# A change to a kernel

A Trainium2 kernel in Tile. Each change is traced through the code before it is run; then its result is given, and at the end why.

## The inputs

From the reference program:

~~~python
kernel_name = 'mk_prb_d1_jaxref_r2_24aaca'
_drawn_inputs = setup_inputs
def setup_inputs(seed: int=0):
    np.random.seed(seed)
    _w = jnp.asarray
    def _L0_attn_setup():
        import jax, jax.numpy as jnp
        import numpy as np
        EMB = 512
        HEADS = 16
        HEAD_DIM = EMB // HEADS
        key = jax.random.key(seed)
        ks = jax.random.split(key, 5)
        B, N = (2, 1024)
        x = jax.random.normal(ks[0], (B, N, EMB), dtype=jnp.float32)
        lim_qkv = 1.0 / np.sqrt(EMB)
        qkv_w = jax.random.uniform(ks[1], (3 * EMB, EMB), minval=-lim_qkv, maxval=lim_qkv, dtype=jnp.float32)
        qkv_b = jax.random.uniform(ks[2], (3 * EMB,), minval=-lim_qkv, maxval=lim_qkv, dtype=jnp.float32)
        proj_w = jax.random.uniform(ks[3], (EMB, EMB), minval=-lim_qkv, maxval=lim_qkv, dtype=jnp.float32)
        proj_b = jax.random.uniform(ks[4], (EMB,), minval=-lim_qkv, maxval=lim_qkv, dtype=jnp.float32)
        return {'x': x, 'qkv_w': qkv_w, 'qkv_b': qkv_b, 'proj_w': proj_w, 'proj_b': proj_b}
    _L0_attn_in = _L0_attn_setup()
    def _L0_ffn_setup():
        import jax, jax.numpy as jnp
        import numpy as np
        TOP_K = 2
        key = jax.random.key(seed)
        ks = jax.random.split(key, 6)
        B, S, D, E = (8, 2048, 512, 8)
        s = 1.0 / np.sqrt(D)
        return {'x': jax.random.normal(ks[0], (B, S, D), dtype=jnp.float32), 'Wr': jax.random.normal(ks[1], (D, E), dtype=jnp.float32) * s, 'br': jnp.zeros((E,), dtype=jnp.float32), 'W1': jax.random.normal(ks[2], (E, D, D), dtype=jnp.float32) * s, 'b1': jnp.zeros((E, D), dtype=jnp.float32), 'W2': jax.random.normal(ks[3], (E, D, D), dtype=jnp.float32) * s, 'b2': jnp.zeros((E, D), dtype=jnp.float32)}
    _L0_ffn_in = _L0_ffn_setup()
    _d = {'L0_attn_x': _L0_attn_in['x'], 'L0_attn_qkv_w': _L0_attn_in['qkv_w'], 'L0_attn_qkv_b': _L0_attn_in['qkv_b'], 'L0_attn_proj_w': _L0_attn_in['proj_w'], 'L0_attn_proj_b': _L0_attn_in['proj_b'], 'L0_ffn_Wr': _L0_ffn_in['Wr'], 'L0_ffn_br': _L0_ffn_in['br'], 'L0_ffn_W1': _L0_ffn_in['W1'], 'L0_ffn_b1': _L0_ffn_in['b1'], 'L0_ffn_W2': _L0_ffn_in['W2'], 'L0_ffn_b2': _L0_ffn_in['b2']}
    _x0 = _d['L0_attn_x']
    _d['L0_attn_x'] = jax.random.normal(jax.random.fold_in(jax.random.key(seed), 1), (4, 2048, 512), dtype=_x0.dtype)
    del _x0
    return _d
def setup_inputs(seed=0):
    import zlib
    import numpy as np
    out = dict(_drawn_inputs(seed))
    spreads = {'L0_ffn_br': (0.0, 0.1), 'L0_ffn_b1': (0.0, 0.1), 'L0_ffn_b2': (0.0, 0.1)}
    factors = {'L0_attn_qkv_w': 3.531, 'L0_attn_qkv_b': 4.175, 'L0_attn_proj_b': 3.037}
    for name, (base, spread) in spreads.items():
        noise = np.random.default_rng([zlib.crc32(name.encode()), seed]).standard_normal(out[name].shape)
        drawn = base * np.exp(spread * noise) if base else spread * noise
        out[name] = jnp.asarray(drawn.astype(out[name].dtype))
    for name, factor in factors.items():
        out[name] = (out[name] * factor).astype(out[name].dtype)
    return out
~~~

## The kernel

This version passes the check below. Lines that stand in the diff are not repeated here, as marked.

~~~python
from contextlib import ExitStack
import concourse.bass as bass
import concourse.tile as tile
from concourse import mybir
from concourse.bass import ds, ts
# ... lines 6 to 11 stand in the diff
AX = mybir.AxisListType
SP = mybir.EngineType.SP
P = 128
HEADS = 16
HD = 32
GH = P // HD
# ... lines 18 to 23 stand in the diff
    tc: tile.TileContext,
    x: bass.AP,
    qkv_wT: bass.AP,
    qkv_bT: bass.AP,
    v_b: bass.AP,
    proj_wT: bass.AP,
    proj_b: bass.AP,
    Wr: bass.AP,
    br: bass.AP,
    W1: bass.AP,
    b1T: bass.AP,
    W2: bass.AP,
    b2: bass.AP,
    out: bass.AP,
):
    nc = tc.nc
    B, N, D = x.shape
    E = Wr.shape[1]
    DC = D // P
    NT = N // P
    NCH = N // CH
# ... lines 45 to 344 stand in the diff
    d = np.asarray(i["L0_attn_proj_b"]).shape[0]
    return {
        "x": i["L0_attn_x"],
        "qkv_wT": np.asarray(i["L0_attn_qkv_w"]).T,
        "qkv_bT": qkv_b.reshape(-1, P).T,
        "v_b": qkv_b[2 * d :].reshape(1, -1),
        "proj_wT": np.asarray(i["L0_attn_proj_w"]).T,
        "proj_b": np.asarray(i["L0_attn_proj_b"]).reshape(1, -1),
        "Wr": i["L0_ffn_Wr"],
        "br": np.asarray(i["L0_ffn_br"]).reshape(1, -1),
        "W1": i["L0_ffn_W1"],
        "b1T": b1.reshape(b1.shape[0], -1, P).transpose(0, 2, 1),
        "W2": i["L0_ffn_W2"],
        "b2": i["L0_ffn_b2"],
    }
def kernel(**inputs):
    import numpy as _np
    import concourse.bacc as _bacc
    import concourse.tile as _tile
    from concourse import mybir as _mybir
    from concourse.bass_utils import run_bass_kernel_spmd as _run
    nc = _bacc.Bacc("TRN2", target_bir_lowering=False, num_devices=1)
    arrays, args = {}, []
    for name, a in _laid_out(inputs).items():
        a = _np.ascontiguousarray(a)
        arrays[f"in_{name}_dram"] = a
        args.append(nc.dram_tensor(f"in_{name}_dram", a.shape, _mybir.dt.from_np(a.dtype), kind="ExternalInput").ap())
    shape = arrays["in_x_dram"].shape
    args.append(nc.dram_tensor("out_0_dram", shape, _mybir.dt.from_np(_np.dtype("float32")), kind="ExternalOutput").ap())
    with _tile.TileContext(nc) as tc:
        block_kernel(tc, *args)
    r = _run(nc, [arrays], core_ids=[0])
    return r.results[0]["out_0_dram"]
~~~

## The check

Each version is built for the chip and then run in the instruction-level simulator with its race detector on. The run must end, and the outputs must be finite and agree with the reference within bounds. A version can fail by a data race, a semaphore race, a deadlock, NaN or inf, wrong values, a read of memory that it has not written, or a refusal by the build. The simulator fills memory that was never written with NaN and refuses most reads of bytes that still belong to an earlier tile. Tile gives a tile its slot at its first write; tiles of one tag take their slots in the order in which the code first writes them, while other ready work may be reordered; a deadlock over slots is found when the kernel is built. The race detector takes semaphore waits and drains, with what follows from them, as order. Queue order serves between TensorE's matmuls and transposes, except in the row-tile case below; on another engine it does not order a compute instruction's write after an earlier compute instruction's read, whatever the distance. It also counts as data races, when nothing orders them, two engines on one PSUM bank and 32-partition quadrant, reads included; two matmuls from different row tiles of one tiling mode into one bank and quadrant; and two Pool instructions in which different Q7 cores both read or both write the same 16 partitions, the cores being counted from each operand's start partition. A wait on an engine's compute instruction covers its earlier compute instructions. Most reads of SBUF or PSUM bytes last written under another tensor's name are refused, padding included.

## Change 1, to the kernel above

~~~diff
--- before.py
+++ after.py
@@ -6,6 +6,7 @@
 from concourse.masks import make_identity
 from concourse._compat import with_exitstack
 F32 = mybir.dt.float32
+BF16 = mybir.dt.bfloat16
 U32 = mybir.dt.uint32
 AF = mybir.ActivationFunctionType
 ALU = mybir.AluOpType
@@ -18,6 +19,108 @@
 TOP_K = 2
 EPS = 1e-5
 CH = 512
+AHEAD = 6
+WARN = 4
+class Plan:
+    def __init__(self, B, DC, NCH, NT, TPC):
+        self.per_group = NCH * NT
+        self.per_seq = DC * self.per_group
+        self.units = B * self.per_seq
+        self.lead = NT + AHEAD
+        self.items = {}
+        self.extra = {}
+        self.uses = []
+        self.first_load = {}
+        slots = list(range(-self.lead, 0)) + list(range(1, self.units, 2))
+        fixed = {}
+        for G in range(1, B * DC):
+            base = (G - 1) * self.per_group
+            b, g = divmod(G, DC)
+            for c in range(NCH):
+                for n, kind in enumerate(("k", "v", "q")):
+                    fixed[base + 2 * (6 + 4 * c + n) + 1] = (kind, b, g, c)
+        for b in range(1, B):
+            q1 = (b - 1) * self.per_seq + self.per_group
+            q2 = q1 + self.per_group
+            for n in range(NT):
+                self.extra.setdefault(q1 + 2 * (16 + n) + 1, []).append(("stats", b, n))
+                self.extra.setdefault(q2 + 2 * (1 + n) + 1, []).append(("normal", b, n))
+                self.extra.setdefault(q2 + 2 * (2 + n) + 1, []).append(("turn", b, n))
+            self.extra.setdefault(q2 + 1, []).append(("root", b, 0))
+            for c in range(NCH):
+                self.first_load[("xf", (b, c))] = self.first_load[("xq", (b, c))] = (
+                    q2 + 2 * (2 + TPC * c + TPC - 1) + 1 + 2
+                )
+        ffn = []
+        for b in range(B):
+            t0 = slots[0] if b == 0 else self.first_load[("xf", (b, 0))] + WARN
+            for c in range(NCH):
+                part = [("w1", b, c, k, f) for k in range(TOP_K) for f in range(DC)]
+                part += [("w2", b, c, k, i) for k in range(TOP_K) for i in range(TPC)]
+                ffn.append((t0, part))
+        proj = []
+        for b in range(B):
+            for qc in range(NCH):
+                if b == B - 1 and qc >= NCH - 2:
+                    continue
+                done = (b + 1) * self.per_seq - self.per_group + NT * (qc + 1) + 14
+                self.first_load[("xl", ("at", b, qc))] = done + 1
+                proj.append((done + 1 + WARN, [("proj", b, qc, i) for i in range(TPC)]))
+        current = []
+        for s in slots:
+            if s in fixed:
+                self.items[s] = [fixed.pop(s)]
+                continue
+            if not current:
+                for queue in (proj, ffn):
+                    if queue and queue[0][0] <= s:
+                        current = queue.pop(0)[1]
+                        break
+            if current:
+                self.items[s] = [current.pop(0)]
+        assert not fixed and not proj and not ffn and not current, (proj, ffn, current)
+        for s in slots:
+            for it in self.items.get(s, []):
+                for tag, key in self.needs(it):
+                    self.uses.append((s, tag, key))
+            for kind, b, n in self.extra.get(s, []):
+                if kind in ("stats", "normal"):
+                    self.uses.append((s, "xl", (kind, b, n // TPC)))
+        self.uses.append((self.units, "wb", ("proj",)))
+        for s, tag, key in self.uses:
+            if tag == "prow":
+                self.first_load[tag, key] = 0
+    @staticmethod
+    def needs(item):
+        kind, b = item[:2]
+        if kind in "kqv":
+            g, c = item[2:]
+            return [("xq", (b, c)), ("w" + kind, g)]
+        if kind == "w1":
+            c, k, f = item[2:]
+            return [("xf", (b, c)), ("w1", (b, k, f))]
+        if kind == "w2":
+            c, k, i = item[2:]
+            return [("wb", ("w2", b, k)), ("row", (b, c, i))]
+        qc, i = item[2:]
+        return [("xl", ("at", b, qc)), ("wb", ("proj",)), ("prow", (b, qc, i))]
+    def loads(self, bufs, start):
+        live, last = {}, {}
+        out = {}
+        for s, tag, key in self.uses:
+            tiles = live.setdefault(tag, [])
+            if key not in [t[0] for t in tiles]:
+                free = start
+                if len(tiles) == bufs[tag]:
+                    free = tiles.pop(0)[1]
+                at = max(free, s - 2 * WARN, start, self.first_load.get((tag, key), start))
+                assert at < s, (s, tag, key, at, free)
+                out.setdefault(at, []).append((s, tag, key))
+                tiles.append([key, s])
+            for t in tiles:
+                if t[0] == key:
+                    t[1] = s + 2 if tag in ("row", "prow") else s
+        return {at: sorted(v, key=lambda e: e[0]) for at, v in out.items()}
 @with_exitstack
 def block_kernel(
     ctx: ExitStack,
@@ -45,300 +148,474 @@
     TPC = CH // P
     SCALE = float(HD) ** -0.5
     PSUM = bass.MemoryType.PSUM
+    plan = Plan(B, DC, NCH, NT, TPC)
+    LEAD = plan.lead
+    ctx.enter_context(tc.manual_schedule())
     const = ctx.enter_context(tc.tile_pool(name="const", bufs=1))
-    expert = ctx.enter_context(tc.tile_pool(name="expert", bufs=1))
-    xnt_pool = ctx.enter_context(tc.tile_pool(name="xnt", bufs=NCH))
-    att_pool = ctx.enter_context(tc.tile_pool(name="att", bufs=DC))
-    work = ctx.enter_context(tc.tile_pool(name="work", bufs=5))
+    kv_pool = ctx.enter_context(tc.tile_pool(name="kv", bufs=2 * NCH))
     p_pool = ctx.enter_context(tc.tile_pool(name="p", bufs=4))
-    rows = ctx.enter_context(tc.tile_pool(name="rows", bufs=3))
-    shifts = ctx.enter_context(tc.tile_pool(name="shifts", bufs=2))
-    small = ctx.enter_context(tc.tile_pool(name="small", bufs=4))
-    ps = ctx.enter_context(tc.tile_pool(name="ps", bufs=3, space=PSUM))
-    ps_acc = ctx.enter_context(tc.tile_pool(name="ps_acc", bufs=1, space=PSUM))
-    def big(name):
-        return ps.tile([P, 2, CH], F32, tag="big", name=name)
+    pair = ctx.enter_context(tc.tile_pool(name="pair", bufs=2))
+    stream = ctx.enter_context(tc.tile_pool(name="stream", bufs=1))
+    small = ctx.enter_context(tc.tile_pool(name="small", bufs=2))
+    ps_s = ctx.enter_context(tc.tile_pool(name="ps_s", bufs=4, space=PSUM))
+    ps_m = ctx.enter_context(tc.tile_pool(name="ps_m", bufs=2, space=PSUM))
+    def bank(name):
+        return ps_s.tile([P, CH], F32, tag="bank", name=name)
+    def rows_of(j):
+        return slice(j * HD, (j + 1) * HD)
+    xn_dram, att_dram, part_dram = {}, {}, {}
+    for b in range(B):
+        for c in range(NCH):
+            xn_dram[b, c] = tc.dram_tile([P, DC, CH], F32, name=f"xn_dram_{b}_{c}")
+            att_dram[b, c] = tc.dram_tile([P, DC, CH], F32, name=f"att_dram_{b}_{c}")
+            for i in range(TPC):
+                part_dram[b, c, i] = tc.dram_tile([P, D], F32, name=f"part_dram_{b}_{c}_{i}")
+    BUFS = {"xq": 1, "xf": 1, "xl": 1, "wk": 1, "wq": 1, "wv": 1, "w1": 4, "wb": 2, "row": 4,
+            "prow": 2}
+    held = {}
+    experts = {}
+    def expert(b, k):
+        if (b, k) not in experts:
+            experts[b, k] = nc.values_load(
+                chosen[b : b + 1, k : k + 1], engines=[SP], min_val=0, max_val=E - 1,
+                skip_runtime_bounds_check_because="max_index gives columns of E scores",
+            )
+        return experts[b, k]
+    def x_rows(b, c):
+        return x[b, ts(c, CH), :].rearrange("(t p) d -> p t d", p=P)
+    def load(tag, key):
+        name = f"{tag}_" + "_".join(str(k) for k in (key if isinstance(key, tuple) else (key,)))
+        shape = {"xq": [P, DC, CH], "xf": [P, DC, CH], "xl": [P, TPC, D], "wb": [P, DC, D],
+                 "row": [P, D], "prow": [P, D]}.get(tag, [P, DC, P])
+        t = stream.tile(shape, F32, tag=tag, name=name, bufs=BUFS[tag])
+        held[tag, key] = t
+        if tag in ("xq", "xf"):
+            nc.sync.dma_start(t, xn_dram[key])
+        elif tag == "xl" and key[0] == "at":
+            nc.sync.dma_start(t, att_dram[key[1:]])
+        elif tag == "xl":
+            nc.sync.dma_start(t, x_rows(*key[1:]))
+        elif tag in ("wq", "wk", "wv"):
+            col = "qkv".index(tag[1]) * D + key * P
+            nc.sync.dma_start(t, qkv_wT.rearrange("(c p) n -> p c n", p=P)[:, :, col : col + P])
+        elif tag == "w1":
+            b, k, f = key
+            src = W1[ds(expert(b, k), 1)].rearrange("o (c p) f -> p (o c) f", p=P)
+            nc.sync.dma_start(t, src[:, :, ts(f, P)])
+        elif tag == "wb" and key[0] == "proj":
+            nc.sync.dma_start(t, proj_wT.rearrange("(c p) n -> p c n", p=P))
+        elif tag == "wb":
+            src = W2[ds(expert(*key[1:]), 1)].rearrange("o (c p) f -> p (o c) f", p=P)
+            nc.sync.dma_start(t, src)
+        elif tag == "row":
+            b, c, i = key
+            nc.sync.dma_start(t, x[b, c * CH + i * P : c * CH + (i + 1) * P, :])
+        else:
+            nc.sync.dma_start(t, part_dram[key])
+        return t
     ident = const.tile([P, P], F32, name="ident")
     make_identity(nc, ident)
-    ones = const.tile([P, P], F32, name="ones")
+    ident_b = const.tile([P, P], BF16, name="ident_b")
+    nc.vector.tensor_copy(ident_b, ident)
+    ones = const.tile([P, HD], F32, name="ones")
     nc.gpsimd.memset(ones, 1.0)
+    ones_b = const.tile([P, P], BF16, name="ones_b")
+    nc.gpsimd.memset(ones_b, 1.0)
     spread = []
     for i in range(2):
-        t = const.tile([P, GH, HD], F32, name=f"spread{i}")
+        t = const.tile([P, TPC, GH, HD], BF16, name=f"spread{i}")
         nc.gpsimd.memset(t, 0.0)
         spread.append(t)
-    first = const.tile([B, D], F32, name="first")
+    first = pair.tile([B, D], F32, tag="att", name="first")
     nc.sync.dma_start(first, x[:, 0, :])
+    x_first = []
+    for c, tag in enumerate(("xl", "xf", "h", "h")):
+        t = stream.tile([P, TPC, D], F32, tag=tag, name=f"x_0_{c}", bufs=2 if tag == "h" else 1)
+        x_first.append(t)
+    nc.sync.dma_start(x_first[0], x_rows(0, 0))
     wr_sb = const.tile([P, DC, E], F32, name="wr_sb")
     nc.sync.dma_start(wr_sb, Wr.rearrange("(c p) e -> p c e", p=P))
     br_sb = const.tile([B, E], F32, name="br_sb")
     nc.sync.dma_start(br_sb, br.to_broadcast([B, E]))
-    def load_x(b, c):
-        t = work.tile([P, TPC, D], F32, tag="work", name=f"x_{b}_{c}")
-        nc.sync.dma_start(t, x[b, ts(c, CH), :].rearrange("(t p) d -> p t d", p=P))
-        return t
-    x_chunks = {(0, 0): load_x(0, 0)}
-    wqkv = const.tile([P, DC, 3 * D], F32, name="wqkv")
-    wqkv_src = qkv_wT.rearrange("(c p) n -> p c n", p=P)
-    for i in range(3):
-        nc.sync.dma_start(wqkv[:, :, ts(i, D)], wqkv_src[:, :, ts(i, D)])
     bqkv = const.tile([P, 3 * DC], F32, name="bqkv")
     nc.sync.dma_start(bqkv, qkv_bT)
     bv_bc = const.tile([P, D], F32, name="bv_bc")
+    for tag in ("wk", "wq"):
+        load(tag, 0)
+    nc.sync.dma_start(x_first[1], x_rows(0, 1))
+    load("wv", 0)
     nc.sync.dma_start(bv_bc, v_b.to_broadcast([P, D]))
-    pb_bc = const.tile([P, D], F32, name="pb_bc")
-    nc.sync.dma_start(pb_bc, proj_b.to_broadcast([P, D]))
-    wproj = const.tile([P, DC, D], F32, name="wproj")
-    nc.sync.dma_start(wproj, proj_wT.rearrange("(c p) n -> p c n", p=P))
-    nc.gpsimd.tensor_scalar(wproj, wproj, 2.0, None, ALU.mult)
-    def layernorm(t, n, name):
+    for c in range(2, NCH):
+        nc.sync.dma_start(x_first[c], x_rows(0, c))
+    def stats(mv, n, t):
+        st = small.tile([P, 6], F32, tag="st", name="st")
         np_ = t.shape[0]
-        mv = small.tile([P, TPC, 2], F32, tag="mv", name=f"mv_{name}")
-        for i in range(n):
-            st = small.tile([P, 6], F32, tag="st", name=f"st_{name}_{i}")
-            nc.vector.bn_stats(st[:np_], t[:, i, :])
-            nc.vector.bn_aggr(mv[:np_, i, :], st[:np_])
-        sd = small.tile([P, TPC], F32, tag="sd", name=f"sd_{name}")
-        nc.vector.tensor_scalar(sd[:np_, :n], mv[:np_, :n, 1], EPS, None, ALU.add)
-        nc.scalar.activation(sd[:np_, :n], sd[:np_, :n], AF.Sqrt)
-        nc.vector.reciprocal(sd[:np_, :n], sd[:np_, :n])
-        for i in range(n):
-            nc.vector.tensor_scalar(
-                t[:, i, :], t[:, i, :], mv[:np_, i, 0:1], sd[:np_, i : i + 1],
-                ALU.subtract, ALU.mult,
-            )
-    layernorm(first.rearrange("p (o d) -> p o d", o=1), 1, "first")
-    pt = big("first_ps")
+        nc.vector.bn_stats(st[:np_], t)
+        nc.vector.bn_aggr(mv[:np_, n, :], st[:np_])
+    def root(mv, sd, nb, a, z, np_=P):
+        nc.vector.tensor_scalar(sd[:np_, a:z], mv[:np_, a:z, 1], EPS, None, ALU.add)
+        nc.scalar.activation(sd[:np_, a:z], sd[:np_, a:z], AF.Sqrt)
+        nc.vector.reciprocal(sd[:np_, a:z], sd[:np_, a:z])
+        nc.gpsimd.tensor_tensor(nb[:np_, a:z], mv[:np_, a:z, 0], sd[:np_, a:z], ALU.mult)
+        nc.gpsimd.tensor_scalar(nb[:np_, a:z], nb[:np_, a:z], -1.0, None, ALU.mult)
+    def normal(t, sd, nb, n):
+        np_ = t.shape[0]
+        nc.scalar.activation(
+            t, t, AF.Identity, bias=nb[:np_, n : n + 1], scale=sd[:np_, n : n + 1]
+        )
+    def stat_tiles(b):
+        return [
+            small.tile([P, NT] + s, F32, tag=t, name=f"{t}_{b}")
+            for t, s in (("mv", [2]), ("sd", []), ("nb", []))
+        ]
+    def turn(dst, t, i, name):
+        pt = bank(f"xt_{name}")
+        for d in range(DC):
+            nc.tensor.transpose(pt[:, ts(d, P)], t[:, ts(d, P)], ident)
+        nc.vector.tensor_copy(dst[:, :, ts(i, P)], pt.rearrange("p (d t) -> p d t", d=DC))
+    mv, sd, nb = stat_tiles("first")
+    stats(mv, 0, first)
+    root(mv, sd, nb, 0, 1, B)
+    normal(first, sd, nb, 0)
+    pt = bank("first_ps")
     for c in range(DC):
-        nc.tensor.transpose(pt[:, 0, c * B : (c + 1) * B], first[:, ts(c, P)], ident[:B, :B])
+        nc.tensor.transpose(pt[:, c * B : (c + 1) * B], first[:, ts(c, P)], ident[:B, :B])
     firstT = const.tile([P, DC, B], F32, name="firstT")
-    nc.vector.tensor_copy(firstT.rearrange("p c b -> p (c b)"), pt[:, 0, : DC * B])
-    sc = big("route_ps")
+    nc.vector.tensor_copy(firstT.rearrange("p c b -> p (c b)"), pt[:, : DC * B])
+    sc = bank("route_ps")
     for c in range(DC):
         nc.tensor.matmul(
-            sc[:B, 0, :E], firstT[:, c, :], wr_sb[:, c, :], start=(c == 0), stop=(c == DC - 1)
+            sc[:B, :E], firstT[:, c, :], wr_sb[:, c, :], start=(c == 0), stop=(c == DC - 1)
         )
     scores = const.tile([B, E], F32, name="scores")
-    nc.vector.tensor_tensor(scores, sc[:B, 0, :E], br_sb, ALU.add)
+    nc.vector.tensor_tensor(scores, sc[:B, :E], br_sb, ALU.add)
     best = const.tile([B, 8], F32, name="best")
     chosen = const.tile([B, 8], U32, name="chosen")
     nc.vector.max(best, scores)
     nc.vector.max_index(chosen, best, scores)
-    def load_experts(b):
-        w1s, w2s, b1s, b2s = [], [], [], []
-        for k in range(TOP_K):
-            e = nc.values_load(
-                chosen[b : b + 1, k : k + 1], engines=[SP], min_val=0, max_val=E - 1,
-                skip_runtime_bounds_check_because="max_index gives columns of E scores",
-            )
-            w1 = expert.tile([P, DC, D], F32, tag=f"w1_{k}", name=f"w1_{b}_{k}")
-            nc.sync.dma_start(
-                w1, W1[ds(e, 1)].rearrange("o (c p) f -> p (o c) f", p=P)
-            )
-            bb1 = expert.tile([P, DC], F32, tag=f"b1_{k}", name=f"b1_{b}_{k}")
-            nc.sync.dma_start(bb1, b1T[ds(e, 1)].rearrange("o p c -> p (o c)"))
-            w2 = expert.tile([P, DC, D], F32, tag=f"w2_{k}", name=f"w2_{b}_{k}")
-            nc.sync.dma_start(
-                w2, W2[ds(e, 1)].rearrange("o (c p) f -> p (o c) f", p=P)
-            )
-            bb2 = rows.tile([P, D], F32, tag="row", name=f"b2_{b}_{k}")
-            nc.sync.dma_start(bb2, b2[ds(e, 1), :].to_broadcast([P, D]))
-            w1s.append(w1)
-            w2s.append(w2)
-            b1s.append(bb1)
-            b2s.append(bb2)
-        bias = expert.tile([P, D], F32, tag="bias", name=f"bias_{b}")
-        nc.vector.tensor_tensor(bias, b2s[0], b2s[1], ALU.add)
-        nc.vector.scalar_tensor_tensor(bias, bias, 0.5, pb_bc, ALU.mult, ALU.add)
-        return w1s, w2s, b1s, bias
-    def phase_a(b, c):
-        t = x_chunks.pop((b, c), None)
-        if t is None:
-            t = load_x(b, c)
-        layernorm(t, TPC, f"{b}_{c}")
-        xnT = xnt_pool.tile([P, DC, CH], F32, tag="xnT", name=f"xnT_{b}_{c}")
-        for i in range(TPC):
-            pt = big(f"xt_{b}_{c}_{i}")
-            for d in range(DC):
-                nc.tensor.transpose(pt[:, 0, ts(d, P)], t[:, i, ts(d, P)], ident)
-            nc.any.tensor_copy(
-                xnT[:, :, ts(i, P)], pt[:, 0, :].rearrange("p (d t) -> p d t", d=DC)
-            )
-        return xnT
-    def project_qk(b, g, xnT, which):
-        t = work.tile([P, N], F32, tag="work", name=f"{'qk'[which]}T_{b}_{g}")
-        col = which * D + g * P
-        for cc in range(NCH // 2):
-            pp = big(f"{'qk'[which]}ps_{b}_{g}_{cc}")
-            for h in range(2):
+    kT, qT, vs = {}, {}, {}
+    hT, bias, b1s = {}, {}, {}
+    def with_bias(dst, src, col, on_dve):
+        if on_dve:
+            nc.vector.tensor_scalar(dst, src, col, None, ALU.add)
+        else:
+            nc.scalar.activation(dst, src, AF.Identity, bias=col)
+    def qkv(kind, b, g, c, xn, w, on_dve=False):
+        pp = bank(f"{kind}ps_{b}_{g}_{c}")
+        if kind == "v":
+            t = kv_pool.tile([P, TPC, P], F32, tag="v", name=f"v_{b}_{g}_{c}")
+            for i in range(TPC):
                 for d in range(DC):
                     nc.tensor.matmul(
-                        pp[:, h, :], wqkv[:, d, col : col + P], xnT[2 * cc + h][:, d, :],
-                        start=(d == 0), stop=(d == DC - 1),
-                    )
-            nc.vector.tensor_scalar(
-                t[:, ts(cc, 2 * CH)], pp.rearrange("p h n -> p (h n)"),
-                bqkv[:, which * DC + g : which * DC + g + 1], None, ALU.add,
-            )
-        return t
-    def project_v(b, g, xnT):
-        t = work.tile([P, NT, P], F32, tag="work", name=f"v_{b}_{g}")
-        col = 2 * D + g * P
-        for cc in range(NT // 8):
-            pp = big(f"vps_{b}_{g}_{cc}")
-            for i in range(8):
-                kt = 8 * cc + i
-                for d in range(DC):
-                    nc.tensor.matmul(
-                        pp[:, i // TPC, ts(i % TPC, P)],
-                        xnT[kt // TPC][:, d, ts(kt % TPC, P)], wqkv[:, d, col : col + P],
+                        pp[:, ts(i, P)], xn[:, d, ts(i, P)], w[:, d, :],
                         start=(d == 0), stop=(d == DC - 1),
                     )
             nc.vector.tensor_tensor(
-                t[:, ts(cc, 8), :], pp.rearrange("p h (t n) -> p (h t) n", t=TPC),
-                bv_bc[:, ts(g, P)].rearrange("p (o n) -> p o n", o=1).to_broadcast([P, 8, P]),
+                t, pp.rearrange("p (t n) -> p t n", t=TPC),
+                bv_bc[:, ts(g, P)].rearrange("p (o n) -> p o n", o=1).to_broadcast([P, TPC, P]),
                 ALU.add,
             )
-        return t
-    class RowMax:
-        def __init__(self, b, g, qc, qT, kT):
-            self.name, self.qc, self.qT, self.kT = f"{b}_{g}_{qc}", qc, qT, kT
-            self.negm = shifts.tile([P, CH], F32, tag="negm", name=f"negm_{self.name}")
-            self.ready = None
-        def unit(self, u):
-            self.flush()
-            i, kc = divmod(u, NCH)
-            if kc == 0:
-                self.mx = small.tile([P, GH, NCH], F32, tag="mx", name=f"mx_{self.name}_{i}")
-            pp = [big(f"m{h}_{self.name}_{u}") for h in range(2)]
+            vs[b, g, c] = t
+            return
+        t = kv_pool.tile([P, CH], F32, tag=kind, name=f"{kind}T_{b}_{g}_{c}",
+                         bufs=2 * NCH if kind == "k" else NCH + 2)
+        for d in range(DC):
+            nc.tensor.matmul(pp, w[:, d, :], xn[:, d, :], start=(d == 0), stop=(d == DC - 1))
+        col = "qkv".index(kind) * DC + g
+        with_bias(t, pp, bqkv[:, col : col + 1], on_dve)
+        (kT if kind == "k" else qT)[b, g, c] = t
+    def dense(item, U, on_dve):
+        kind, b = item[:2]
+        tiles = [held[n] for n in plan.needs(item)]
+        if kind in "kqv":
+            qkv(kind, *item[1:], *tiles, on_dve=on_dve)
+        elif kind == "w1":
+            c, k, f = item[2:]
+            xn, w = tiles
+            if f == 0:
+                hT[k] = stream.tile([P, DC, CH], F32, tag="h", name=f"h_{b}_{c}_{k}", bufs=2)
+            pp = bank(f"hps_{b}_{c}_{k}_{f}")
+            for d in range(DC):
+                nc.tensor.matmul(pp, w[:, d, :], xn[:, d, :], start=(d == 0), stop=(d == DC - 1))
+            with_bias(hT[k][:, f, :], pp, b1s[b, k][:, f : f + 1], on_dve)
+            if f == DC - 1:
+                at = U + 2 if U > 0 or U == -1 else U + 1
+                curves[at] = hT[k]
+        elif kind == "w2":
+            c, k, i = item[2:]
+            w, row = tiles
+            pp = bank(f"ops_{b}_{c}_{k}_{i}")
+            for f in range(DC):
+                nc.tensor.matmul(
+                    pp, hT[k][:, f, ts(i, P)], w[:, f, :], start=(f == 0), stop=(f == DC - 1)
+                )
+            nc.vector.scalar_tensor_tensor(row, pp, 0.5, row, ALU.mult, ALU.add)
+            if k == TOP_K - 1:
+                later(U + 2, lambda: nc.sync.dma_start(part_dram[b, c, i], row))
+        else:
+            qc, i = item[2:]
+            at, w, row = tiles
+            pp = bank(f"prps_{b}_{qc}_{i}")
+            for g in range(DC):
+                nc.tensor.matmul(
+                    pp, at[:, g, ts(i, P)], w[:, g, :], start=(g == 0), stop=(g == DC - 1)
+                )
+            finish(b, qc, i, pp, row, U)
+    def finish(b, qc, i, pp, row, U):
+        tok = qc * CH + i * P
+        nc.vector.tensor_tensor(row, pp, row, ALU.add)
+        later(U + 2, lambda: nc.sync.dma_start(out[b, tok : tok + P, :], row))
+    def load_bias(b):
+        t = small.tile([P, D], F32, tag="bias", name=f"bias_{b}")
+        other = stream.tile([P, D], F32, tag="prow", name=f"b2_{b}", bufs=BUFS["prow"])
+        pb = stream.tile([P, D], F32, tag="prow", name=f"pb_{b}", bufs=BUFS["prow"])
+        nc.sync.dma_start(t, b2[ds(expert(b, 0), 1), :].to_broadcast([P, D]))
+        nc.sync.dma_start(other, b2[ds(expert(b, 1), 1), :].to_broadcast([P, D]))
+        nc.sync.dma_start(pb, proj_b.to_broadcast([P, D]))
+        for k in range(TOP_K):
+            b1s[b, k] = small.tile([P, DC], F32, tag=f"b1_{k}", name=f"b1_{b}_{k}")
+            nc.sync.dma_start(b1s[b, k], b1T[ds(expert(b, k), 1)].rearrange("o p c -> p (o c)"))
+        bias[b] = t
+        return t, other, pb
+    def sum_bias(t, other, pb):
+        nc.gpsimd.tensor_tensor(t, t, other, ALU.add)
+        nc.gpsimd.tensor_scalar(t, t, 0.5, None, ALU.mult)
+        nc.gpsimd.tensor_tensor(t, t, pb, ALU.add)
+    mv, sd, nb = stat_tiles(0)
+    for c in range(NCH):
+        t = x_first[c]
+        for i in range(TPC):
+            stats(mv, c * TPC + i, t[:, i, :])
+        root(mv, sd, nb, c * TPC, (c + 1) * TPC)
+        xn = stream.tile([P, DC, CH], F32, tag="xs" if c % 2 == 0 else "xq", name=f"xnT_0_{c}")
+        for i in range(TPC):
+            normal(t[:, i, :], sd, nb, c * TPC + i)
+            turn(xn, t[:, i, :], i, f"0_{c}_{i}")
+        nc.sync.dma_start(xn_dram[0, c], xn)
+        for kind in "kqv":
+            qkv(kind, 0, 0, c, xn, held["w" + kind, 0])
+    def place(u):
+        rest, kt = divmod(u, NT)
+        rest, qc = divmod(rest, NCH)
+        return (*divmod(rest, DC), qc, kt)
+    mx, negm, sacc, psums, sums, pT = {}, {}, {}, {}, {}, {}
+    curves, waiting, ends = {}, {}, []
+    def later(u, do):
+        waiting.setdefault(u, []).append(do)
+    def score_max(u, pair_of, tiles):
+        b, g, qc, n = place(u)
+        i, kc = divmod(n, NCH)
+        h = pair_of
+        if n == 0 and (b, g, qc) not in mx:
+            mx[b, g, qc] = small.tile([P, GH, TPC, NCH], F32, tag="mx", name=f"mx_{b}_{g}_{qc}")
+        t = ps_m.tile([P, 2, CH], F32, tag="m", name=f"m{h}_{u}")
+        for j in (2 * h, 2 * h + 1):
+            r = rows_of(j)
+            nc.tensor.matmul(
+                t[:, j % 2, :], qT[b, g, qc][r, ts(i, P)], kT[b, g, kc][r, :],
+                start=True, stop=True,
+            )
+        tiles.append((mx[b, g, qc][:, 2 * h : 2 * h + 2, i, kc], t))
+    def shift(u, heads, tiles):
+        b, g, qc, kt = place(u)
+        for j in heads:
+            tiles[j] = bank(f"s{j}_{u}")
+            r = rows_of(j)
+            nc.tensor.matmul(
+                tiles[j], ones_b[r, :], negm[b, g, qc][r, :], start=True, stop=False
+            )
+    def score(u, heads, tiles):
+        b, g, qc, kt = place(u)
+        for j in heads:
+            r = rows_of(j)
+            nc.tensor.matmul(
+                tiles[j], kT[b, g, kt // TPC][r, ts(kt % TPC, P)], qT[b, g, qc][r, :],
+                start=False, stop=True,
+            )
+    def weigh(u):
+        b, g, qc, kt = place(u)
+        acc = bank(f"acc_{u}")
+        for n in range(2):
             for j in range(GH):
-                r = slice(j * HD, (j + 1) * HD)
+                r = rows_of(j)
                 nc.tensor.matmul(
-                    pp[j // 2][:, j % 2, :],
-                    self.qT[r, self.qc * CH + i * P : self.qc * CH + (i + 1) * P],
-                    self.kT[r, ts(kc, CH)], start=True, stop=True,
+                    acc[r, :], vs[b, g, (kt + n) // TPC][:, (kt + n) % TPC, r],
+                    pT[u + n][:, j, :], start=(n == 0), stop=(n == 1),
                 )
+        if kt == 0:
+            sacc[b, g, qc] = pair.tile([P, CH], F32, tag="sacc", name=f"sacc_{b}_{g}_{qc}")
+            nc.vector.tensor_copy(sacc[b, g, qc], acc)
+        else:
+            t = sacc[b, g, qc]
+            nc.vector.tensor_tensor(t, acc, t, ALU.add)
+    def add_weights(u):
+        b, g, qc, kt = place(u)
+        if kt == 0:
+            return
+        if kt == 1:
+            psums[b, g, qc] = pair.tile([P, GH, CH], F32, tag="psum", name=f"psum_{b}_{g}_{qc}")
+            nc.gpsimd.tensor_tensor(psums[b, g, qc], pT[u - 1], pT[u], ALU.add)
+        else:
+            nc.gpsimd.tensor_tensor(psums[b, g, qc], psums[b, g, qc], pT[u], ALU.add)
+    def add_keys(where, ps):
+        for j in range(GH):
+            nc.tensor.matmul(
+                ps[rows_of(j), :], ones, psums[where][:, j, :], start=True, stop=True
+            )
+        sums[where] = pair.tile([P, CH], F32, tag="sums", name="sums_%d_%d_%d" % where, bufs=1)
+        nc.scalar.activation(sums[where], ps, AF.Identity)
+    def split(where, n):
+        neg = small.tile([P, GH, TPC], F32, tag="neg", name="neg_%d_%d_%d" % where)
+        nc.vector.tensor_reduce(neg, mx[where], AX.X, ALU.min)
+        def rest():
+            s = spread[n % 2].rearrange("p i j d -> p j i d")
+            for part in range(3):
+                nc.gpsimd.tensor_copy(s[:, :, :, part], neg)
+                if part < 2:
+                    nc.gpsimd.tensor_tensor(neg, neg, s[:, :, :, part], ALU.subtract)
+        return rest
+    def turn_maxima(where, n):
+        negm[where] = small.tile([P, CH], BF16, tag="negm", name="negm_%d_%d_%d" % where)
+        pt = ps_s.tile([P, CH], BF16, tag="bank", name="mt_%d_%d_%d" % where)
+        for i in range(TPC):
+            nc.tensor.transpose(
+                pt[:, ts(i, P)], spread[n % 2][:, i].rearrange("p j d -> p (j d)"), ident_b
+            )
+        nc.vector.tensor_copy(negm[where], pt)
+    att = {}
+    def divide(where):
+        att[where] = pair.tile([P, CH], F32, tag="att", name="att_%d_%d_%d" % where)
+        nc.gpsimd.tensor_tensor(att[where], sacc[where], sums[where], ALU.mult)
+    loads = plan.loads(BUFS, -LEAD - 1)
+    norms = {}
+    for s, tag, key in loads.get(-LEAD - 1, []):
+        load(tag, key)
+    sum_bias(*load_bias(0))
+    row_ready = {}
+    for U in range(-LEAD, plan.units):
+        second = U >= 0
+        first_pass = U + LEAD if U + LEAD < plan.units else None
+        chunk, kt = divmod(U, NT)
+        b, g, qc, _ = place(U) if second else (0, 0, 0, 0)
+        maxima, tiles = [], {}
+        if second and first_pass is not None:
             for h in range(2):
-                nc.vector.tensor_reduce(
-                    self.mx[:, 2 * h : 2 * h + 2, kc], pp[h], AX.X, ALU.max, negate=True
+                heads = (2 * h, 2 * h + 1)
+                shift(U, heads, tiles)
+                score_max(first_pass, 1 - h, maxima)
+                score(U, heads, tiles)
+        elif second:
+            shift(U, range(GH), tiles)
+            score(U, range(GH), tiles)
+        else:
+            for h in range(2):
+                score_max(first_pass, 1 - h, maxima)
+        if second:
+            pT[U] = p_pool.tile([P, GH, CH], F32, tag="p", name=f"p_{U}")
+            for j in range(GH):
+                nc.scalar.activation(pT[U][:, j, :], tiles[j], AF.Exp, scale=SCALE)
+        curve = curves.pop(U, None)
+        if curve is not None:
+            flat = curve.rearrange("p f n -> p (f n)")
+            nc.scalar.activation(flat, flat, AF.Gelu)
+        for dst, t in maxima:
+            nc.vector.tensor_reduce(dst, t, AX.X, ALU.max, negate=True)
+        last = U + LEAD
+        if first_pass is not None and last % NT == NT - 1:
+            where, n = place(last)[:3], last // NT
+            rest = split(where, n)
+            mark = U
+            pending = (rest, where, n, mark)
+        if last % NT == 0 and 0 < last <= plan.units:
+            pending[0]()
+        before = place(U - NT)[:3] if U >= NT else None
+        if before is not None and kt in (5, 7, 9, 11):
+            q = ts((kt - 5) // 2, P)
+            nc.vector.reciprocal(sums[before][:, q], sums[before][:, q])
+        if before is not None and kt == 12:
+            divide(before)
+            later(U + 2, lambda w=before: nc.sync.dma_start(
+                att_dram[w[0], w[2]][:, w[1], :], att[w]))
+        for t, key in row_ready.pop(U, []):
+            nc.gpsimd.tensor_tensor(t, t, bias[key[0]], ALU.add)
+        if second:
+            add_weights(U)
+        if second and U % 2 == 0:
+            if U >= 2:
+                weigh(U - 2)
+            if kt == 4 and before is not None:
+                add_keys(before, bank("keys_%d_%d_%d" % before))
+        for step, sb, n in plan.extra.get(U, []):
+            if step == "stats":
+                if n == 0:
+                    norms[sb] = stat_tiles(sb)
+                stats(norms[sb][0], n, held["xl", ("stats", sb, n // TPC)][:, n % TPC, :])
+            elif step == "root":
+                root(*norms[sb], 0, NT)
+            elif step == "normal":
+                normal(held["xl", ("normal", sb, n // TPC)][:, n % TPC, :], *norms[sb][1:], n)
+            else:
+                c, i = divmod(n, TPC)
+                if i == 0:
+                    xs = stream.tile([P, DC, CH], F32, tag="xs", name=f"xnT_{sb}_{c}")
+                turn(xs, held["xl", ("normal", sb, c)][:, i, :], i, f"{sb}_{n}")
+                if i == TPC - 1:
+                    later(U + 1, lambda sb=sb, c=c, xs=xs: nc.sync.dma_start(xn_dram[sb, c], xs))
+        if last % NT == 3 and NT < last <= plan.units + 3:
+            turn_maxima(*pending[1:3])
+        for item in plan.items.get(U, []):
+            dense(item, U, curve is not None)
+        for do in waiting.pop(U, []):
+            do()
+        for s, tag, key in loads.get(U, []):
+            t = load(tag, key)
+            if tag == "row":
+                row_ready.setdefault(U + 4, []).append((t, key))
+        if g == 2 and qc == 0 and kt == 0 and second and b + 1 < B:
+            new_bias = load_bias(b + 1)
+        if g == 2 and qc == 0 and kt == 5 and second and b + 1 < B:
+            sum_bias(*new_bias)
+        for n, c in ((16, NCH - 1), (1, NCH - 2)):
+            if U == plan.units - n:
+                tags = ("xf", "xs") if c == NCH - 1 else ("xl", "xq")
+                t, rows = (
+                    stream.tile([P, TPC, D], F32, tag=tag, name=f"end_{tag}") for tag in tags
                 )
-            if kc == NCH - 1:
-                s = spread[i % 2]
-                nc.vector.tensor_reduce(s[:, :, 0], self.mx, AX.X, ALU.min)
-                self.ready = (i, s)
-        def flush(self):
-            if self.ready is None:
-                return
-            i, s = self.ready
-            self.ready = None
-            pt = big(f"mt_{self.name}_{i}")
-            nc.tensor.transpose(pt[:, 0, :P], s.rearrange("p j d -> p (j d)"), ident)
-            nc.vector.tensor_copy(self.negm[:, ts(i, P)], pt[:, 0, :P])
-    def attend(b, g, qc, qT, kT, v, negm, attT, ahead):
-        acc = ps_acc.tile([P, 2, CH], F32, tag="acc", name=f"acc_{b}_{g}_{qc}")
-        def weigh(kt, pT):
-            for half in range(2):
-                for j in range(GH):
-                    r = slice(j * HD, (j + 1) * HD)
-                    nc.tensor.matmul(
-                        acc[r, half, :], ones[:, :HD] if half else v[:, kt, r],
-                        pT[j // 2][:, j % 2, :], start=(kt == 0), stop=(kt == NT - 1),
-                    )
-        before = None
-        for kt in range(NT):
-            sp = [big(f"s{h}_{b}_{g}_{qc}_{kt}") for h in range(2)]
-            for shift in range(2):
-                for j in range(GH):
-                    r = slice(j * HD, (j + 1) * HD)
-                    nc.tensor.matmul(
-                        sp[j // 2][:, j % 2, :],
-                        ones[r, :] if shift else kT[r, ts(kt, P)],
-                        negm[r, :] if shift else qT[r, ts(qc, CH)],
-                        start=not shift, stop=bool(shift),
-                    )
-            pT = []
-            for h in range(2):
-                t = p_pool.tile([P, 2, CH], F32, tag="p", name=f"p{h}_{b}_{g}_{qc}_{kt}")
-                nc.scalar.activation(t, sp[h], AF.Exp, scale=SCALE)
-                pT.append(t)
-            if ahead is not None:
-                ahead.unit(kt)
-            if before is not None:
-                weigh(*before)
-            before = (kt, pT)
-        weigh(*before)
-        if ahead is not None:
-            ahead.flush()
-        rec = shifts.tile([P, CH], F32, tag="rec", name=f"rec_{b}_{g}_{qc}", bufs=1)
-        nc.vector.reciprocal(rec, acc[:, 1, :])
-        nc.vector.tensor_tensor(attT[:, ts(qc, CH)], acc[:, 0, :], rec, ALU.mult)
-    def phase_d(b, c, xnT, attT, w):
-        w1s, w2s, b1s, bias = w
-        hT = []
-        for k in range(TOP_K):
-            t = work.tile([P, DC, CH], F32, tag="work", name=f"h_{b}_{c}_{k}")
-            for fp in range(DC // 2):
-                pp = big(f"hps_{b}_{c}_{k}_{fp}")
-                for h in range(2):
-                    f = 2 * fp + h
-                    for d in range(DC):
-                        nc.tensor.matmul(
-                            pp[:, h, :], w1s[k][:, d, ts(f, P)], xnT[:, d, :],
-                            start=(d == 0), stop=(d == DC - 1),
-                        )
-                    nc.scalar.activation(
-                        t[:, f, :], pp[:, h, :], AF.Gelu, bias=b1s[k][:, f : f + 1]
-                    )
-            hT.append(t)
-        for i in range(TPC):
-            tok = c * CH + i * P
-            row = rows.tile([P, D], F32, tag="row", name=f"row_{b}_{c}_{i}")
-            nc.sync.dma_start(row, x[b, tok : tok + P, :])
-            nc.gpsimd.tensor_tensor(row, row, bias, ALU.add)
-            if i % 2 == 0:
-                pp = big(f"ops_{b}_{c}_{i}")
-            terms = [(attT[g][:, tok : tok + P], wproj[:, g, :]) for g in range(DC)]
-            terms += [
-                (hT[k][:, f, ts(i, P)], w2s[k][:, f, :]) for k in range(TOP_K) for f in range(DC)
-            ]
-            for n, (lhsT, rhs) in enumerate(terms):
-                nc.tensor.matmul(
-                    pp[:, i % 2, :], lhsT, rhs, start=(n == 0), stop=(n == len(terms) - 1)
-                )
-            nc.vector.scalar_tensor_tensor(
-                row, pp[:, i % 2, :], 0.5, row, ALU.mult, ALU.add
-            )
-            nc.sync.dma_start(out[b, tok : tok + P, :], row)
-    xnT = [phase_a(0, c) for c in range(NCH)]
-    for b in range(B):
-        w = load_experts(b)
-        attT = []
-        qT, kT = (project_qk(b, 0, xnT, i) for i in range(2))
-        ahead = RowMax(b, 0, 0, qT, kT)
-        for u in range(NT):
-            ahead.unit(u)
-        ahead.flush()
+                for i in range(TPC):
+                    nc.sync.dma_start(rows[:, i, :], part_dram[B - 1, c, i])
+                n = DC - 1 if c == NCH - 1 else DC
+                nc.sync.dma_start(t[:, :n, :], att_dram[B - 1, c][:, :n, :])
+                ends += [t, rows]
+    U = plan.units
+    weigh(U - 2)
+    where = place(U - 1)[:3]
+    w = held["wb", ("proj",)]
+    for i in range(TPC):
+        pp = bank(f"last2_{i}")
         for g in range(DC):
-            v = project_v(b, g, xnT)
-            attT.append(att_pool.tile([P, N], F32, tag="attT", name=f"attT_{b}_{g}"))
-            nxt = (None, None)
-            for qc in range(NCH):
-                now = ahead
-                if qc < NCH - 1:
-                    ahead = RowMax(b, g, qc + 1, qT, kT)
-                elif g < DC - 1:
-                    nxt = tuple(project_qk(b, g + 1, xnT, i) for i in range(2))
-                    ahead = RowMax(b, g + 1, 0, *nxt)
-                else:
-                    ahead = None
-                attend(b, g, qc, qT, kT, v, now.negm, attT[g], ahead)
-            qT, kT = nxt
-        later = []
-        for c in range(NCH):
-            phase_d(b, c, xnT[c], attT, w)
-            if b < B - 1:
-                later.append(phase_a(b + 1, c))
-        xnT = later
+            nc.tensor.matmul(
+                pp, ends[2][:, g, ts(i, P)], w[:, g, :], start=(g == 0), stop=(g == DC - 1)
+            )
+        finish(B - 1, NCH - 2, i, pp, ends[3][:, i, :], U)
+    keys = ps_m.tile([P, 2, CH], F32, tag="m", name="keys_last")
+    add_keys(where, keys[:, 0, :])
+    tail = []
+    for i in range(TPC):
+        pp = bank(f"last1_{i}")
+        for g in range(DC - 1):
+            nc.tensor.matmul(pp, ends[0][:, g, ts(i, P)], w[:, g, :], start=(g == 0), stop=False)
+        tail.append(pp)
+    for i in range(TPC):
+        nc.vector.reciprocal(sums[where][:, ts(i, P)], sums[where][:, ts(i, P)])
+    divide(where)
+    for i in range(TPC):
+        nc.tensor.matmul(
+            tail[i], att[where][:, ts(i, P)], w[:, DC - 1, :], start=False, stop=True
+        )
+        finish(B - 1, NCH - 1, i, tail[i], ends[1][:, i, :], U)
+    for u in sorted(waiting):
+        for do in waiting[u]:
+            do()
 def _laid_out(i):
     import numpy as np
     qkv_b, b1 = np.asarray(i["L0_attn_qkv_b"]), np.asarray(i["L0_ffn_b1"])
~~~

### Trace

1. Hunks in order.
- Hunk 1: adds `BF16`.
- Hunk 2: adds `AHEAD`, `WARN` and `Plan`, which gives dense work to slots and computes load times per tag.
- Hunk 3: `tc.manual_schedule()`; new pools `kv`, `pair`, `stream`, `ps_s` (4), `ps_m` (2); DRAM tiles `xn_dram`, `att_dram`, `part_dram`; the row maximum as three bf16 parts; weighted values in pairs of key tiles; key sums through GpSimd; a loop over U; a separate tail.

2. Sizes: B=4, D=512, N=2048, so DC=4, NT=16, NCH=4, TPC=4. `per_group`=64, `per_seq`=256, `units`=1024, `LEAD`=22.

3. PSUM: `bank` takes 4 × 2 KiB and `m` takes 2 × 4 KiB, so exactly 8 banks.

4. SBUF bytes per partition:
- const: 512+256+128+256+2048+128+32+64+2048+64+32+32+32 = 5632.
- kv: k 16384, v 16384, q 12288 = 45056.
- p: 32768.
- pair: att 4096, sacc 4096, psum 16384, sums 2048 = 26624.
- stream: xq, xf, xl, xs 32768; wk, wq, wv 6144; w1 8192; wb 16384; row 8192; prow 4096; h 16384 = 92160.
- small: about 7488.
The total is 209728 against the roughly 208 KiB that the Trainium skill's SBUF page calls usable. It fits with about 3,100 spare.

5. Do the plan's asserts hold? There are 22+512=534 slots. Fixed items take 180, FFN 256, proj 56: 492. For b=1 to 401 the 128 odd slots hold 48+16+64 exactly. b=3 starts at 657 and its FFN ends near 907. Projections for b=3 start at 995 and 1011, ending at 1017. Nothing remains.

6. Are k, q and v ready? Group G with base 64(G-1) writes them at base+13 to base+41; its first `score_max` is at base+42. q has 6 buffers: q(G,2) at base+33 takes q(G-1,0), last read at base+15; q(G,3) at base+41 takes q(G-1,1), last read at base+31. k and v have 8 and replace group G-2. These reuses follow the last readers.

7. Maxima of chunk n: `split` at U=16n-7, `rest` at 16n-6, `turn_maxima` at 16n-3, first `shift` at 16n. `spread` alternates. Columns 0 to 2 of each head are written and the others were zeroed. Summing three bf16 parts restores about 24 bits of the negated maximum. The transpose has bf16 in and bf16 out, which the PSUM page allows. `last == units` and `units+3` are still reached by the loop, so the last chunk gets its `negm`.

8. PSUM accumulation: `shift` has `start=True` and `score` `start=False` into the same bank, from the same row tile j. Each head has its own bank, and so do the `m` halves, so different row tiles do not meet in a bank without the reader's wait. `weigh` and `add_keys` put four column tiles in separate quadrants of a bank; each quadrant starts its own group. No `first_mm` clears a live neighbour.

9. Weights: `pT` has 4 buffers. At U=4, slot 0 is needed, and pT[0] was read by `weigh(0)` at U=2 and `add_weights(1)`. `psum` is first written at kt=1 from both tiles, and read at kt=4 of the next chunk. `sums` is written at kt=4, inverted in quarters at 5, 7, 9, 11 and read at 12. The `att` DMA goes at kt=14. The last `weigh(U - 2)` is after the loop. Every key tile counts once.

10. FFN in the lead: w1 at -22 to -15, w2 at -14 to -7. Gelu of k=0 is at -18 and of k=1 at -14, both before the reads. Loads at -23 bypass `row_ready`; is a row among them? The first row has s-8=-22, so no row misses its bias. In chunk 1, w1 k=1 ends at U=3, Gelu at 5, and k=1's w2 starts at U=19.

11. Row reuse: `t[1] = s + 2`, and `waiting.pop` runs before the loads of that U, so the store precedes the new tile. `load_bias(b+1)` borrows both `prow` slots at 256b+128 and finishes at +133; projections next need them from 256b+245, for the first projection at 256b+253. No collision.

12. DRAM: `xn_dram[b,c]` is stored one unit after its last `turn`, and `first_load` is one later. `att_dram` of chunk qc is stored at `done`, loaded from `done + 1`. At U=1023, `att_dram[3,2]` was issued at 1022. `ends[0]` takes only g=0 to 2, and the tail reads only those from it; g=3 comes from `att[where]`.

13. xl has one buffer. Does its last use cover `turn`? `Plan` records only `if kind in ("stats", "normal")`. With q2: normal 3 is at q2+9, turn 3 at q2+11, normal 4 at q2+11. So `at` = max(q2+9, q2+3) = q2+9: the next xl tile's DMA is issued while four transposes of the old tile come later in the code. This is a real miscount.

14. Does it close a cycle? The new DMA must wait for the release, hence for turn 3. On TensorE before turn 3 stand scores and weights of q2+10 and q2+11, which need no load issued behind that DMA; the dense item of q2+11 comes after the extras. In `extra`, turn 3 is appended before normal 4. So if only SP stops, TensorE reaches turn 3, the slot frees, and normal 4 waits for its load: a stall only. If `manual_schedule` kept one global order instead, the build would find a deadlock. The printed lines do not show which.

15. Arithmetic: `part_dram` holds x + proj_b + 0.5(b2 sum) + 0.5·FFN, and `finish` adds the projection once. This equals the former doubled wproj with factor 0.5. Normalisation is scale·x − mean·scale, the same form.

16. Tail: `tail` holds 4 banks, while `keys` comes from `ps_m`, so no bank is asked for while all four are held. xf and xs are idle at 1008; xl (last 1017) and xq at 1023. Remaining `waiting` stores are flushed.

17. Weighing: orders, reuses and values close. The one open place is the xl load before `turn`, which is safe where Tile's release waits for every accessor and the engines advance separately. The forecast is a pass, with a slot deadlock at the build as the main alternative. The riskiest access is the new xl write at q2+9, covered by the release that includes `turn(xs, held["xl", ("normal", sb, c)]...)`.

Verdict before the run: it passes the check (chance of passing: 70 in 100).

### Result

The version passed the check.

## Why change 1 passed

A near version deadlocked:

~~~text
DeadlockException: Deadlock detected!
Tile prow_0_0_2_10732 (needed by I-10733, InstDMACopy from kernel.py::214) is waiting for a slot of tag 'prow' of pool 'stream' (bufs=2); all of that tag's slots are held by prow_0_0_0_10432, prow_0_0_1_10504.
Tile m1_281_10918 (needed by I-10919, InstMatmult from kernel.py::414) is waiting for a slot of tag 'm' of pool 'ps_m' (bufs=2); all of that tag's slots are held by m0_280_10890, m1_280_10881.
If the tiles on a line above must be live at the same time, raise bufs= for their tag or give some of them another tag.
  line 651, in kernel: with _tile.TileContext(nc) as tc:
~~~

From that version to this one:

~~~diff
--- before.py
+++ after.py
@@ -120,5 +120,5 @@
             for t in tiles:
                 if t[0] == key:
-                    t[1] = s
+                    t[1] = s + 2 if tag in ("row", "prow") else s
         return {at: sorted(v, key=lambda e: e[0]) for at, v in out.items()}
 @with_exitstack
~~~

The easiest place to break is the two-slot `prow` tag. `finish` adds into a row at slot s but queues its store on SP with `later(U + 2, ...)`, while `Plan.loads` decides when SP issues the DMA that refills a slot.

With `t[1] = s`, and projections on odd slots two apart, tile 2 has s0+4. Its load gets at = max(s0, s0+4-8) = s0, two units before tile 0's store. SP keeps the written order here, so the load waits for a slot whose release needs a store behind it on SP.

The message shows exactly this: prow_0_0_2 waits, held by prow_0_0_0 and prow_0_0_1. The `m1_281` wait (U = 281-22 = 259) is likely a follow-on.

With `t[1] = s + 2 if tag in ("row", "prow") else s` the load comes at s0+2. `for do in waiting.pop(U, [])` stands before the loads of that U, so the store is issued first, and s0+2 < s0+4 satisfies `assert at < s`. The rule comes from the code and the message, not from a skill page.

On a chip. No chip run of this version is shown, and a pass in the simulator leaves that open.

The trace in hindsight. Step 11 decided it: it names `t[1] = s + 2` and the store ahead of the loads. It gives no trip numbers; s0, s0+2 and s0+4 supply them. The SBUF sum recounts to 209728 bytes, leaving about 3,100. Step 13's numbers also recount: the `xl` load falls at q2+9 and turn 3 at q2+11. Step 14 left open whether `manual_schedule` keeps one global order, which no printed line shows. The pass settles that this load does not deadlock the build: turn 3 needs nothing that SP issues after it.

To carry over. When hand-planned loads refill a small tag and a delayed store on the same queue is the old tile's last access, check that the planner's release slot is that of the store, and that the store is written before the loads of that slot.
